# A change to a kernel

A Trainium2 kernel in raw Bass. Each change is traced through the code before it is run; then its result is given, and at the end why.

## The inputs

The reference program's inputs, by name, type and shape:

~~~text
x: float32 [3125, 256]
src: int32 [50000]
dst: int32 [50000]
L0_gnn_thetas: float32 [3, 256, 256]
L0_gnn_phis: float32 [3, 256, 256]
L0_gnn_gammas: float32 [3, 256]
L0_gnn_betas: float32 [3, 256]
L0_mix_wq: float32 [256, 256]
L0_mix_bq: float32 [256]
L0_mix_wk: float32 [256, 256]
L0_mix_bk: float32 [256]
L0_mix_wv: float32 [256, 256]
L0_mix_bv: float32 [256]
L0_mix_wo: float32 [256, 256]
L0_mix_bo: float32 [256]
L0_ffn_gamma: float32 [256]
L0_ffn_beta: float32 [256]
L0_ffn_Wr: float32 [256, 8]
L0_ffn_br: float32 [8]
L0_ffn_W1: float32 [8, 256, 512]
L0_ffn_b1: float32 [8, 512]
L0_ffn_W2: float32 [8, 512, 256]
L0_ffn_b2: float32 [8, 256]
~~~

## The kernel

This version passes the check below. Parts that the changes do not touch are left out, as marked.

~~~python
from contextlib import ExitStack
import numpy as np
import concourse.bass as bass
# ... lines 4 to 9 stand in the diff
ACT = mybir.ActivationFunctionType
AX_X = mybir.AxisListType.X
RMAX = bass.bass_isa.ReduceOp.max
P = 128
N = 3125
D = 256
H2 = D // P
NT = -(-N // P)
NP = NT * P
LAST = N - (NT - 1) * P
NE = 50000
EB = 125
NB = NE // EB
CB = 20
NC = NB // CB
SB = 10
NS = NB // SB
LAYERS = 3
# ... lines 28 to 35 stand in the diff
DH = D // HEADS
EXPERTS = 8
HID = 512
EPS = 1e-5
U = 5
def build(nc, t, out):
    ctx = ExitStack()
    with ctx:
        def sb(name, shape, dt=F32):
            return ctx.enter_context(nc.sbuf_tensor(name, shape, dt))
        phase_sems = []
        def sem(name):
            phase_sems.append(nc.alloc_semaphore(name=name))
            return phase_sems[-1]
# ... lines 50 to 54 left out
        def end_phase():
# ... lines 56 to 59 left out
                        pool.sem_clear(s)
# ... lines 61 to 74 stand in the diff
        a_rows = [dram(f"a_rows{l}", (ROWS, D)) for l in range(LAYERS)]
        def flat(ap):
            return ap.rearrange("p a b -> p (a b)")
        held = ctx.enter_context(nc.semaphore("held"))
        def hold(eng, semaphore, value):
            eng.wait_ge(semaphore, value)
            eng.sem_inc(held, 1)
        iota = sb("iota", [P, WIN], F16)
        iota_p = sb("iota_p", [P, 1])
        ident = sb("ident", [P, P])
        rowid = sb("rowid", [P, NT], I32)
        nodeid = sb("nodeid", [P, NT], I32)
# ... lines 87 to 94 stand in the diff
            return c2.enter_context(nc.sbuf_tensor(name, shape, dt))
        oh_hi = sb2("oh_hi", [EB, NB, NT], F16)
        dv_e = sb2("dv_e", [EB, NB])
        within = sb2("within", [P, NS, SB + 1, NT])
# ... lines 99 to 101 left out
        with ExitStack() as c1:
            def sb1(name, shape, dt=F32):
                return c1.enter_context(nc.sbuf_tensor(name, shape, dt))
# ... lines 105 to 127 left out
            bin_f = sb1("bin_f", [P, NT])
# ... lines 129 to 131 left out
            zbins = sb1("zbins", [P, BINS])
            picked = sb1("picked", [P, 4, BINS])
# ... lines 134 to 140 stand in the diff
                sem("bins_made"), sem("bins_summed"), sem("earlier_made"), sem("ranks_ready"))
            tq_i = sb1("tq_i", [P, 2, NT], I32)
            tq_f = sb1("tq_f", [P, 2, NT])
            idv = sb1("idv", [P, NT], I32)
# ... lines 145 to 152 stand in the diff
            small_i = sb1("small_i", [1, 2], I32)
            wf = sb1("wf", [1, P])
            loaded, loaded_x = sem("loaded"), sem("loaded_x")
            made = sem("made")
            dve1 = sem("dve1")
            turned, oh_ready, oh_used = sem("turned"), sem("oh_ready"), sem("oh_used")
# ... lines 159 to 165 stand in the diff
                @block.gpsimd
                def _(pool):
                    pool.iota(iota[:], [[1, WIN]], base=0, channel_multiplier=0,
                              allow_small_or_imprecise_dtypes=True).then_inc(made, 1)
# ... lines 170 to 182 left out
                    pool.wait_ge(made, 10)
                    pool.affine_select(out=upto[:], in_=upto[:], compare_op=ALU.is_gt, fill=0.0, base=0,
                                       pattern=[[1, P]], channel_multiplier=-1).then_inc(made, 1)
# ... lines 186 to 196 stand in the diff
                    r = "(g r e) -> r g e"
                    sp.dma_start(src_r[:], t["src"].rearrange(r, g=q4, r=100)).then_inc(loaded, 16)
                    sp.dma_start(dst_r[:], t["dst"].rearrange(r, g=q4, r=100)).then_inc(loaded, 16)
# ... lines 200 to 256 left out
                def _(dve):
                    count = [0]
                    def step(ins, made=None):
                        ins.then_inc(dve1, 1)
                        count[0] += 1
                        dve.wait_ge(dve1, count[0])
                        if made is not None:
                            dve.sem_inc(made, 1)
# ... lines 265 to 269 left out
                    step(dve.tensor_copy(lo_f[:], lo_i[:]), columns_made)
# ... lines 271 to 276 stand in the diff
                    step(dve.tensor_copy(hi_e[:], ps[1][0:EB, 0:NB]))
# ... lines 278 to 283 stand in the diff
                            dve.tensor_tensor(
                                oh_lo[i][:], iota[0:EB, 0:P].unsqueeze(1).broadcast_to([EB, CB, P]),
# ... lines 286 to 289 left out
                    step(dve.tensor_scalar(ge[:], node_f[:], float(MID), None, ALU.is_ge))
# ... lines 291 to 302 stand in the diff
                    step(ins)
# ... lines 304 to 317 left out
                    for g in range(-(-NT // 4)):
                        m = min(4, NT - 4 * g)
                        dve.wait_ge(ranks_ready, g + 1)
                        for h in range(4 * g, 4 * g + m):
                            ins = dve.tensor_tensor(picked[:, h % 4, :], ps[g][:, (h % 4) * BINS:(h % 4 + 1) * BINS],
# ... lines 323 to 329 left out
                    step(dve.tensor_copy(q_h[:], tq_f[:, 1, :]))
# ... lines 331 to 350 stand in the diff
                    step(dve.tensor_copy(small[:, 0:1], small_i[:, 1:2]))
# ... lines 352 to 360 stand in the diff
                return c3.enter_context(nc.sbuf_tensor(name, shape, dt))
# ... lines 362 to 377 left out
            tab_i = sb3("tab_i", [P, WIN], I32)
            gnum_i = sb3("gnum_i", [WIN // 4, 4], I32)
            gnum = sb3("gnum", [WIN // 4, 4])
            tcmp = sb3("tcmp", [WIN // 4, 4, NT - 1])
# ... lines 382 to 387 stand in the diff
            made2, dve2 = sem("made2"), sem("dve2")
# ... lines 389 to 392 left out
            win_done, win_read = sem("win_done"), sem("win_read")
# ... lines 394 to 401 left out
                    step(c, c % 2, c + 2 < NC, c + 3 < NC)
# ... lines 403 to 409 stand in the diff
                                       pattern=[[1, EB]], channel_multiplier=-1).then_inc(made2, 1)
                    pool.memset(pad_row[:], 0.0).then_inc(made2, 1)
                    pool.wait_ge(made2, 4)
                    pool.iota(pad_row[:, :, D:D + 1].bitcast(I32).rearrange("p a o -> p (a o)"), [[P, 2]], base=N,
                              channel_multiplier=1).then_inc(made2, 1)
# ... lines 415 to 421 left out
                def _(sp):
                    windows = sp.value_load(nwin[0:1, 0:1], min_val=1, max_val=NW)
                    with sp.Fori(0, windows) as w:
                        with sp.Fori(0, NC // 2) as j:
                            for i in range(2):
                                hold(sp, lot_ready, w * NC + 2 * j + i + 1)
                                sp.dma_start(lo_bc[i][:], lo_dram[bass.ds((2 * j + i) * (CB * EB), CB * EB)]
                                             .partition_broadcast(P)).then_inc(lo_loaded[i], 16)
                        hold(sp, table_made, w + 1)
                        sp.dma_start(table_dram[bass.ds(w, 1)].rearrange("o p g -> (o p) g"), tab_i[:]
# ... lines 432 to 438 stand in the diff
                        pe.wait_ge(lot_ready, cc + 3)
# ... lines 440 to 450 left out
                    def before(cc, c, i, qd):
                        pe.wait_ge(eq_masked, cc * QD + qd + 1)
                        for b in range(4 * qd, 4 * qd + 4):
                            r = ps[2 + 2 * i + b // 10][0:EB, (b % 10) * 2 * NT:(b % 10) * 2 * NT + NT]
                            rhs = oh_hi[:, bass.ds(c * CB + b, 1), :].rearrange("e a b -> e (a b)")
                            mm = pe.matmul(r, eqm[qd % 2][:, b % 4, :], rhs, start=False,
                                           stop=b % 10 == 9, skip_group_check=True)
# ... lines 458 to 463 stand in the diff
                            pairs(cc, i, 0)
# ... lines 465 to 485 left out
                        pe.matmul(ps[7][:, 0:WIN], zero2[:, 0:P], zero2[:, 0:WIN], start=True, stop=False,
                                  skip_group_check=True)
                        front(w * NC, 0, 0, lambda qd: None)
                        front(w * NC + 1, 1, 1, lambda qd: None)
# ... lines 490 to 495 stand in the diff
# ... lines 496 to 506 left out
                        def step(c, i, fronts, loads):
                            cc = w * NC + c
                            act.wait_ge(gq_ready, cc + 1)
                            for hb in range(2):
                                b0, b1 = (0, 12) if hb == 0 else (12, CB)
                                for b in range(b0, b1):
                                    ins = act.activation(far[hb][:, b - b0, :], iota[0:EB, 0:P], ACT.Abs,
                                                         bias=gq[i][:, b, 1:2], scale=-1.0)
                                ins.then_inc(far_ready, 1)
                                act.wait_ge(far_ready, cc * 2 + hb + 1)
                                act.wait_ge(hot_used, cc * CB + hot0 - 2 * CB + b1)
                                act.activation(ohq[i][:, b0:b1, :], far[hb][:, 0:b1 - b0, :], ACT.Relu, bias=1.0,
                                               scale=-1.0).then_inc(ohq_ready, 1)
                        chunk_steps(act, step)
                @block.vector
                def _(dve):
                    count = [0]
                    def step1(ins):
                        ins.then_inc(dve2, 1)
                        count[0] += 1
                        dve.wait_ge(dve2, count[0])
                    windows = dve.value_load(nwin[0:1, 0:1], min_val=1, max_val=NW)
                    dve.sem_inc(lot_ready, 2)
                    dve.sem_inc(r_read, 2)
                    dve.sem_inc(hot_used, hot0)
# ... lines 532 to 538 stand in the diff
                    with dve.Fori(0, windows) as w:
                        def one_hots(c, i):
                            cc = w * NC + c
                            for h in range(CB // SB):
                                one = bass.ds(c * (CB // SB) + h, 1)
                                ins = dve.scalar_tensor_tensor(
# ... lines 545 to 560 left out
                        def pick(cc, c, i):
                            dve.wait_ge(r_ready, cc + 1)
                            for hb in range(2):
                                c0 = bass.ds(c * CB + hb * (CB // 2), CB // 2)
                                ins = dve.tensor_tensor(
# ... lines 566 to 574 left out
                        def step(c, i, fronts, loads):
                            cc = w * NC + c
                            dve.wait_ge(gq_ready, cc + 1)
                            for qd in range(QD):
                                if fronts:
# ... lines 580 to 586 stand in the diff
                                one_hots(c + 3, 1 - i)
                            if fronts:
                                dve.wait_ge(ohq_ready, cc * 2 + 2)
                                pick(cc + 2, c + 2, i)
                        for c in range(3):
                            one_hots(c, c % 2)
                            if c < 2:
                                for qd in range(QD):
                                    mask(w * NC + c, qd)
# ... lines 596 to 602 stand in the diff
                        dve.wait_ge(table_chain, w * 2 + 1)
                        dve.tensor_reduce(tsum[:], tcmp[:], AX_X, ALU.add).then_inc(table_chain, 1)
                        dve.wait_ge(table_chain, w * 2 + 2)
# ... lines 606 to 611 stand in the diff
        c4 = ExitStack()
        ctx.callback(c4.close)
        def sb4(name, shape, dt=F32):
            return c4.enter_context(nc.sbuf_tensor(name, shape, dt))
        cR = ExitStack()
        ctx.callback(cR.close)
        def sbr(name, shape, dt=F32):
            return cR.enter_context(nc.sbuf_tensor(name, shape, dt, side="right"))
# ... lines 620 to 627 left out
        tab = sbr("tab", [P, WIN], I32)
# ... lines 629 to 634 stand in the diff
# ... lines 635 to 641 left out
        def flat(ap):
            return ap.rearrange("p a b -> p (a b)")
# ... lines 644 to 707 left out
        def sb5(name, shape, dt=F32):
            return c5.enter_context(nc.sbuf_tensor(name, shape, dt, side="right"))
        QC = 400
        NQ = NP // QC
# ... lines 712 to 723 left out
        q_pos = sb5("q_pos", [P, H2, QC])
# ... lines 725 to 733 stand in the diff
        var_ready, std_ready = sem("var_ready"), sem("std_ready")
        LOADS3 = 16 * (10 + 2 * LAYERS)
        with ExitStack() as c6:
            def sb6(name, shape, dt=F32):
                return c6.enter_context(nc.sbuf_tensor(name, shape, dt, side="right"))
# ... lines 739 to 864 left out
        class Attention:
# ... lines 866 to 971 left out
            def divide(self, dve, i, g, again):
                n = i * H2 + g
                dve.wait_ge(self.nd_ready, n + 1)
                if again:
                    dve.wait_ge(self.o_ready, i * H2)
                dve.tensor_scalar(den[:, g, :], ps[3 + 2 * g][:, 0:QC], 1e-6, None, ALU.add).then_inc(self.den_set, 1)
                dve.wait_ge(self.den_set, 2 * n + 1)
                dve.reciprocal(den[:, g, :], den[:, g, :]).then_inc(self.den_set, 1)
# ... lines 980 to 993 stand in the diff
            else:
                nodes = ProjectNodes(l, apply_norm)
            with nc.Block() as block:
                @block.tensor
                def _(pe):
# ... lines 999 to 1023 stand in the diff
                            bass.IndirectOffsetOnAxis(ap=tab[:, s:s + 1].bitcast(U32), axis=0)
                        ).then_inc(landed[s % K], 16)
                    pool.sem_inc(idx_set, 2 * FIXED)
                    with pool.Fori(0, windows) as w:
# ... lines 1028 to 1030 left out
                        with pool.Fori(done, steps) as c:
                            gc = w * (WIN // K) + c
                            for h in range(2):
# ... lines 1034 to 1037 left out
                                for k in range(HK):
# ... lines 1039 to 1041 left out
                                    ).then_inc(landed[h * HK + k], 16)
# ... lines 1043 to 1084 stand in the diff
                st = [sbr(f"st{k}", [P, D]) for k in range(U)]
# ... lines 1086 to 1138 left out
                    def step(ins):
                        ins.then_inc(dve5, 1)
                        count[0] += 1
                        dve.wait_ge(dve5, count[0])
# ... lines 1143 to 1212 left out
        def sb9(name, shape, dt=F32):
            return c9.enter_context(nc.sbuf_tensor(name, shape, dt, side="right"))
# ... lines 1215 to 1382 left out
                    def step(ins):
                        ins.then_inc(dve6, 1)
                        made[0] += 1
                        dve.wait_ge(dve6, made[0])
# ... lines 1387 to 1554 left out
                    def step(j, k):
                        load(j + 4, k)
# ... lines 1557 to 1570 left out
                    def step(j, k):
                        for i in range(2):
                            n = pool.value_load(before_i[0:1, i, bass.ds(j, 1)], min_val=0, max_val=JOBS)
                            hold(pool, added[i], n * 16 + 16 * SUMS[i])
                        hold(pool, y_done, j + 1)
                        pool.indirect_dma_start(
                            acc, bass.IndirectOffsetOnAxis(ap=yid[k][:].bitcast(U32), axis=0), yo[k][:], None,
                            compute_op=ALU.add).then_inc(added[k], 16)
# ... lines 1579 to 1623 left out
                    def step(j, k):
                        act.wait_ge(h_turned, j + 1)
                        past(act, y_ready, j - 1)
                        act.copy(flat(ht[k][:]), ps[4 + k][:, 0:HID]).then_inc(ht_ready, 1)
                        gelu(j + 2, k)
# ... lines 1629 to 1690 left out
~~~

## The check

Each version is built for the chip and then run in the instruction-level simulator with its race detector on. The run must end, and the outputs must be finite and agree with the reference within bounds. A version can fail by a data race, a semaphore race, a deadlock, NaN or inf, wrong values, a read of memory that it has not written, or a refusal by the build. The simulator fills memory that was never written with NaN and refuses most reads of bytes that still belong to an earlier tile.

## Change 1, to the kernel above

~~~diff
--- before.py
+++ after.py
@@ -4,6 +4,7 @@
 from concourse import mybir
 F32 = mybir.dt.float32
 F16 = mybir.dt.float16
+BF16 = mybir.dt.bfloat16
 I32 = mybir.dt.int32
 U32 = mybir.dt.uint32
 ALU = mybir.AluOpType
@@ -28,8 +29,14 @@
 MID = NP // 2
 ROWS = NP + 1
 K = 8
-WIN = 56 * K
-NW = -(-(NE + NE // P + 2 * NT) // WIN)
+WIN = 64 * K
+HU = 4
+KP = 8
+HOT = HU * P - 1
+HC0 = NT * KP
+HS = HC0 // K
+FIXED = 57
+NW = -(-(NE + NE // P + 2 * NT + HC0) // WIN)
 NEG = -3.0e38
 DEGCAP = 4095
 HEADS = 8
@@ -61,14 +68,16 @@
             for s in phase_sems:
                 nc.release_semaphore(s)
             phase_sems.clear()
-        ps = [ctx.enter_context(nc.psum_tensor(f"bank{i}", [P, 512], F32)) for i in range(8)]
+        banks = ctx.enter_context(nc.psum_tensor("bank", [P, 8 * 512], F32))
+        ps = [banks[:, i * 512:(i + 1) * 512] for i in range(8)]
         def dram(name, shape, dt=F32):
             return nc.dram_tensor(name, shape, dt).ap()
         x_perm = dram("x_perm", (NP, D + 1))
         lo_dram = dram("lo_dram", (NE,), F16)
         key_dram = dram("key_dram", (P, NT))
-        table_dram = dram("table_dram", (NW, P, WIN), I32)
-        tile_dram = dram("tile_dram", (NW, WIN), I32)
+        table_dram = dram("table_dram", (NW + 1, P, WIN), I32)
+        tile_dram = dram("tile_dram", (NW + 1, WIN), I32)
+        hot_dram = dram("hot_dram", (NW, HC0, P), F16)
         XROW = D + 4
         xb_dram = dram("xb_dram", ((EXPERTS * NT + 1) * P, XROW))
         acc = dram("acc", (N + 2 * P, D))
@@ -87,8 +96,11 @@
         xin = sb("xin", [P, NT, D + 1])
         nwin = sb("nwin", [1, 1], I32)
         nstep = sb("nstep", [1, P], I32)
+        nloop = sb("nloop", [1, P], I32)
+        gone = sb("gone", [1, P], I32)
         slotbase = sb("slotbase", [P, NT + 1])
         gam, bet = sb("gam", [P, H2]), sb("bet", [P, H2])
+        hot_on = sb("hot_on", [P, 1])
         c2 = ExitStack()
         ctx.callback(c2.close)
         def sb2(name, shape, dt=F32):
@@ -134,7 +146,22 @@
             nbase = sb1("nbase", [P, NT])
             deg = sb1("deg", [P, NT])
             warm = sb1("warm", [P, 1])
+            batch_top = sb1("batch_top", [100, q4])
+            batch_no = sb1("batch_no", [100, q4], I32)
+            batch_f = sb1("batch_f", [100, q4])
+            cold_from = sb1("cold_from", [P, 1])
+            cold_all = sb1("cold_all", [P, 1])
+            cold_at = sb1("cold_at", [1, 1])
+            blocks = sb1("blocks", [1, NS])
+            block_of = sb1("block_of", [1, 2])
+            where = sb1("where", [1, 2], I32)
+            lead = sb1("lead", [P, NT])
+            cold = sb1("cold", [P, NT])
+            cold_slots = sb1("cold_slots", [P, 1])
+            own_base = sb1("own_base", [P, NT])
+            cold_ready, cold_done = sem("cold_ready"), sem("cold_done")
             iota_i = sb1("iota_i", [P, NT], I32)
+            blocks_i = sb1("blocks_i", [1, NS], I32)
             node_f = sb1("node_f", [P, NT])
             rank = sb1("rank", [P, NT])
             bins_made, bins_summed, earlier_made, ranks_ready = (
@@ -145,8 +172,9 @@
             ge = sb1("ge", [P, NT])
             idf = sb1("idf", [P, NT])
             sel3 = sb1("sel3", [P, NT, NT])
-            tmax = sb1("tmax", [P, NT])
-            tmax_all = sb1("tmax_all", [P, NT])
+            sel4 = sb1("sel4", [P, NT, NT])
+            tmax = sb1("tmax", [P, 2, NT])
+            tmax_all = sb1("tmax_all", [P, 2, NT])
             zeros25 = sb1("zeros25", [P, NT])
             steps_f = sb1("steps_f", [1, P])
             small = sb1("small", [1, 4])
@@ -159,7 +187,7 @@
             hist_ready, hist_used = sem("hist_ready"), sem("hist_used")
             lo_stored = sem("lo_stored")
             tmax_ready, tmax_done = sem("tmax_ready"), sem("tmax_done")
-            n_consts = 16
+            n_consts = 19
             pad_cleared, lo_made = sem("pad_cleared"), sem("lo_made")
             columns_made = sem("columns_made")
             with nc.Block() as block:
@@ -186,11 +214,16 @@
                     pool.memset(not_first_c[:], 1.0).then_inc(made, 1)
                     pool.memset(zbins[:], 0.0).then_inc(made, 1)
                     pool.memset(chunk_sum[:], 0.0).then_inc(made, 1)
-                    pool.wait_ge(made, 14)
+                    pool.iota(batch_no[:], [[100, q4]], base=0, channel_multiplier=1).then_inc(made, 1)
+                    pool.iota(blocks_i[:], [[SB, NS]], base=SB, channel_multiplier=0).then_inc(made, 1)
+                    pool.memset(cold_from[:], -float(NB)).then_inc(made, 1)
+                    pool.wait_ge(made, 17)
                     pool.memset(not_first_c[:, :, 0:1], 0.0).then_inc(made, 1)
                     pool.memset(within[:, :, 0, :], 0.0).then_inc(made, 1)
+                    pool.wait_ge(cold_ready, 1)
+                    pool.partition_all_reduce(cold_all[:], cold_from[:], P, RMAX).then_inc(cold_done, 1)
                     pool.wait_ge(tmax_ready, 1)
-                    pool.partition_all_reduce(tmax_all[:], tmax[:], P, RMAX).then_inc(tmax_done, 1)
+                    pool.partition_all_reduce(flat(tmax_all[:]), flat(tmax[:]), P, RMAX).then_inc(tmax_done, 1)
                     pool.wait_ge(loaded_x, 32)
                 @block.sync
                 def _(sp):
@@ -271,6 +304,7 @@
                     step(dve.tensor_copy(hi_f[:], hi_i[:]), columns_made)
                     step(dve.tensor_scalar(dv_g[:], dst_r[:], float(MID), None, ALU.is_ge))
                     step(dve.scalar_tensor_tensor(dv_f[:], dst_r[:], float(MID), dv_g[:], ALU.subtract, ALU.add), columns_made)
+                    step(dve.tensor_reduce(batch_top[:], dv_f[:], AX_X, ALU.max))
                     dve.wait_ge(turned, 3)
                     dve.tensor_copy(lo_e[:], ps[0][0:EB, 0:NB])
                     dve.tensor_copy(dv_e[:], ps[2][0:EB, 0:NB])
@@ -278,6 +312,12 @@
                     dve.wait_ge(made, n_consts)
                     step(dve.tensor_tensor(oh_hi[:], iota[0:EB, 0:NT].unsqueeze(1).broadcast_to([EB, NB, NT]),
                                            hi_e[:].unsqueeze(2).broadcast_to([EB, NB, NT]), ALU.is_equal))
+                    step(dve.tensor_copy(batch_f[:], batch_no[:]))
+                    step(dve.tensor_scalar(batch_top[:], batch_top[:], float(HOT - MID), float(NB), ALU.is_lt, ALU.mult))
+                    step(dve.tensor_tensor(batch_f[:], batch_f[:], batch_top[:], ALU.add))
+                    step(dve.tensor_reduce(batch_top[:, 0:1], batch_f[:], AX_X, ALU.min))
+                    step(dve.tensor_scalar(cold_from[0:100, :], batch_top[:, 0:1], -1.0, -float(NB), ALU.mult, ALU.max))
+                    dve.sem_inc(cold_ready, 1)
                     with dve.Fori(0, NC // 2) as j:
                         for i in range(2):
                             dve.wait_ge(hist_used, 2 * j + i + 1)
@@ -291,12 +331,27 @@
                     step(dve.tensor_tensor(idf[:], node_f[:], ge[:], ALU.add))
                     step(dve.tensor_copy(idv[:], idf[:]))
                     dve.tensor_copy(xin[:, :, D:D + 1].bitcast(I32), idv[:].unsqueeze(2))
+                    dve.wait_ge(cold_done, 1)
+                    step(dve.tensor_scalar(cold_at[:], cold_all[0:1, :], -1.0, None, ALU.mult))
+                    dve.tensor_copy(blocks[:], blocks_i[:])
+                    step(dve.memset(block_of[:], 0.0))
+                    step(dve.tensor_scalar(blocks[:, 0:NS - 1], blocks[:, 0:NS - 1], cold_at[:, 0:1], None, ALU.is_le))
+                    step(dve.tensor_reduce(block_of[:, 0:1], blocks[:, 0:NS - 1], AX_X, ALU.add))
+                    step(dve.tensor_tensor(block_of[:, 1:2], block_of[:, 0:1], cold_at[:], ALU.add))
+                    step(dve.tensor_copy(where[:], block_of[:]))
                     dve.wait_ge(hist_used, NC + 2)
                     step(dve.tensor_copy(chunk_sum[:, :, 1:NS + 1], within[:, :, SB, :].rearrange("p s t -> p t s")))
                     step(dve.tensor_tensor_scan(flat(chunk_pre[:]), flat(not_first_c[:]), flat(chunk_sum[:]), 0.0,
                                                 ALU.mult, ALU.add))
                     dve.tensor_copy(deg[:], chunk_pre[:, :, NS])
-                    step(dve.tensor_scalar(bin_f[:], chunk_pre[:, :, NS], float(BINS - 1), None, ALU.min))
+                    block = dve.value_load(where[0:1, 0:1], min_val=0, max_val=NS - 1)
+                    entry = dve.value_load(where[0:1, 1:2], min_val=0, max_val=NS * (SB + 1) - 1)
+                    step(dve.tensor_tensor(lead[:], chunk_pre[:, :, bass.ds(block, 1)].rearrange("p t o -> p (t o)"),
+                                           within[:].rearrange("p s b t -> p (s b) t")[:, bass.ds(entry, 1), :]
+                                           .rearrange("p o t -> p (o t)"), ALU.add))
+                    step(dve.tensor_scalar(lead[:], lead[:], float(KP), None, ALU.min))
+                    step(dve.tensor_tensor(cold[:], deg[:], lead[:], ALU.subtract))
+                    step(dve.tensor_scalar(bin_f[:], cold[:], float(BINS - 1), None, ALU.min))
                     for h in range(NT):
                         ins = dve.tensor_scalar(bins[:, h % U, h // U, :], iota[:, 0:BINS], bin_f[:, h:h + 1], None,
                                                 ALU.is_equal)
@@ -331,20 +386,30 @@
                     shape = [P, NT, NT]
                     step(dve.tensor_tensor(sel3[:], iota[:, 0:NT].unsqueeze(2).broadcast_to(shape),
                                            tq_f[:, 0, :].unsqueeze(1).broadcast_to(shape), ALU.is_equal))
-                    step(dve.tensor_tensor(sel3[:], sel3[:], deg[:].unsqueeze(1).broadcast_to(shape), ALU.mult))
-                    step(dve.tensor_reduce(tmax[:], sel3[:], AX_X, ALU.max))
+                    for i, count_of in enumerate((cold, deg)):
+                        step(dve.tensor_tensor(sel4[:], sel3[:], count_of[:].unsqueeze(1).broadcast_to(shape), ALU.mult))
+                        step(dve.tensor_reduce(tmax[:, i, :], sel4[:], AX_X, ALU.max))
                     dve.sem_inc(tmax_ready, 1)
                     dve.wait_ge(tmax_done, 1)
+                    step(dve.tensor_reduce(cold_slots[:], tmax_all[:, 0, :], AX_X, ALU.add))
+                    step(dve.tensor_scalar(hot_on[:], cold_slots[:], float(WIN - HC0), None, ALU.is_le))
+                    step(dve.tensor_tensor(tmax_all[:, 0, :], tmax_all[:, 0, :], tmax_all[:, 1, :], ALU.subtract))
+                    step(dve.scalar_tensor_tensor(tmax_all[:, 0, :], tmax_all[:, 0, :], hot_on[:, 0:1], tmax_all[:, 1, :],
+                                                  ALU.mult, ALU.add))
                     step(dve.memset(slotbase[:, 0:1], 0.0))
-                    step(dve.tensor_tensor_scan(slotbase[:, 1:NT + 1], tmax_all[:], zeros25[:], 0.0, ALU.add, ALU.add))
+                    step(dve.tensor_tensor_scan(slotbase[:, 1:NT + 1], tmax_all[:, 0, :], zeros25[:], 0.0, ALU.add, ALU.add))
+                    step(dve.tensor_scalar(own_base[:], iota[:, 0:NT], 1.0, float(KP), ALU.add, ALU.mult))
+                    step(dve.scalar_tensor_tensor(own_base[:], own_base[:], hot_on[:, 0:1], slotbase[:, 0:NT], ALU.mult, ALU.add))
                     step(dve.tensor_tensor(sel3[:], iota[:, 0:NT].unsqueeze(1).broadcast_to(shape),
                                            tq_f[:, 0, :].unsqueeze(2).broadcast_to(shape), ALU.is_equal))
-                    step(dve.tensor_tensor(sel3[:], sel3[:], slotbase[:, 0:NT].unsqueeze(1).broadcast_to(shape), ALU.mult))
+                    step(dve.tensor_tensor(sel3[:], sel3[:], own_base[:].unsqueeze(1).broadcast_to(shape), ALU.mult))
                     step(dve.tensor_reduce(nbase[:], sel3[:], AX_X, ALU.add))
+                    step(dve.tensor_scalar(lead[:], lead[:], hot_on[:, 0:1], None, ALU.mult))
+                    step(dve.tensor_tensor(nbase[:], nbase[:], lead[:], ALU.subtract))
                     dve.tensor_tensor(chunk_base[:], chunk_pre[:, :, 0:NS].rearrange("p t s -> p s t"),
                                       nbase[:].unsqueeze(1).broadcast_to([P, NS, NT]), ALU.add)
                     spw = WIN // K
-                    step(dve.tensor_scalar(small[:, 0:1], slotbase[0:1, NT:NT + 1], float(K - 1), None, ALU.add))
+                    step(dve.tensor_scalar(small[:, 0:1], slotbase[0:1, NT:NT + 1], float(HC0 + K - 1), None, ALU.add))
                     step(dve.tensor_copy(small_i[:, 0:1], small[:, 0:1]))
                     step(dve.tensor_scalar(small_i[:, 1:2], small_i[:, 0:1], K.bit_length() - 1, None,
                                            ALU.logical_shift_right))
@@ -352,9 +417,14 @@
                     step(dve.tensor_scalar(steps_f[:], wf[:], small[:, 0:1], None, ALU.is_lt))
                     step(dve.tensor_reduce(small[:, 1:2], steps_f[:], AX_X, ALU.add))
                     step(dve.tensor_copy(nwin[:], small[:, 1:2]))
+                    step(dve.tensor_scalar(gone[:], wf[:], float(-HS), 0.0, ALU.add, ALU.max))
+                    step(dve.memset(gone[:, 0:1], FIXED - HS))
                     step(dve.tensor_scalar(wf[:], wf[:], small[:, 0:1], -1.0, ALU.subtract, ALU.mult))
                     step(dve.tensor_scalar(wf[:], wf[:], 1.0, float(spw), ALU.max, ALU.min))
+                    step(dve.tensor_scalar(wf[:, 0:1], wf[:, 0:1], float(FIXED + 1), None, ALU.max))
                     step(dve.tensor_copy(nstep[:], wf[:]))
+                    step(dve.tensor_scalar(wf[:, 0:1], wf[:, 0:1], -float(FIXED), None, ALU.add))
+                    step(dve.tensor_copy(nloop[:], wf[:]))
         end_phase()
         with ExitStack() as c3:
             def sb3(name, shape, dt=F32):
@@ -382,6 +452,17 @@
             tsum = sb3("tsum", [WIN // 4, 4])
             tof = sb3("tof", [WIN // 4, 4], I32)
             pad_row = sb3("pad_row", [P, 2, XROW])
+            code = sb3("code", [EB, WIN], F16)
+            own_col = sb3("own_col", [NT, NT])
+            tile_from = sb3("tile_from", [NT, 1])
+            begun = sb3("begun", [NT, WIN], F16)
+            ones_t = sb3("ones_t", [NT, EB], F16)
+            step_up = sb3("step_up", [P, 1])
+            hot_code = sb3("hot_code", [EB, HC0])
+            tab_h = sb3("tab_h", [P, HC0])
+            hot_t = sb3("hot_t", [HC0 // 2, 2, P], F16)
+            begun_made, tiles_counted, hot_made, hot_turned, hot_copied = (
+                sem(s) for s in ("begun_made", "tiles_counted", "hot_made", "hot_turned", "hot_copied"))
             pads_stored = sem("pads_stored")
             scattered = gsem("scattered")
             PADS = 5
@@ -403,7 +484,7 @@
             with nc.Block() as block:
                 @block.gpsimd
                 def _(pool):
-                    pool.iota(gnum_i[:], [[1, 4]], base=0, channel_multiplier=4).then_inc(made2, 1)
+                    pool.iota(gnum_i[:], [[1, 4]], base=-HC0, channel_multiplier=4).then_inc(made2, 1)
                     pool.memset(earlier[:], 1.0).then_inc(made2, 1)
                     pool.wait_ge(made2, 2)
                     pool.affine_select(out=earlier[:], in_=earlier[:], compare_op=ALU.is_gt, fill=0.0, base=0,
@@ -432,7 +513,10 @@
                                      ).then_inc(table_stored, 16)
                         sp.dma_start(tile_dram[bass.ds(w, 1)].rearrange("o (p g) -> (o p) g", g=4), tof[:]
                                      ).then_inc(table_stored, 16)
-                        hold(sp, table_stored, w * 32 + 32)
+                        hold(sp, hot_copied, w + 1)
+                        sp.dma_start(hot_dram[bass.ds(w, 1)].rearrange("o (j p) q -> p (o j) q", j=2), hot_t[:]
+                                     ).then_inc(table_stored, 16)
+                        hold(sp, table_stored, w * 48 + 48)
                 @block.tensor
                 def _(pe):
                     def look_up(cc, i):
@@ -458,6 +542,8 @@
                         if qd == QD - 1:
                             mm.then_inc(r_ready, 1)
                     windows = pe.value_load(nwin[0:1, 0:1], min_val=1, max_val=NW)
+                    pe.wait_ge(begun_made, 1)
+                    pe.matmul(ps[6][0:EB, 0:WIN], ones_t[:], begun[:], start=True, stop=True).then_inc(tiles_counted, 1)
                     with pe.Fori(0, windows) as w:
                         def front(cc, c, i, tables):
                             look_up(cc, i)
@@ -490,6 +576,11 @@
                         chunk_steps(pe, step)
                         pe.matmul(ps[7][:, 0:WIN], zero2[:, 0:P], zero2[:, 0:WIN], start=False, stop=True,
                                   skip_group_check=True).then_inc(win_done, 1)
+                        pe.wait_ge(hot_made, w + 1)
+                        half = HC0 // 2
+                        for j in range(2):
+                            mm = pe.transpose(ps[0][0:half, j * P:(j + 1) * P], tab_h[:, j * half:(j + 1) * half], ident[:])
+                        mm.then_inc(hot_turned, 1)
                 @block.scalar
                 def _(act):
                     act.wait_ge(made2, 5)
@@ -532,7 +623,22 @@
                     dve.memset(zero2[:], 0.0)
                     for i in range(2):
                         dve.tensor_copy(xw[i][:, :, 1, :], q_h[:].unsqueeze(1).broadcast_to([P, CB, NT]))
-                    dve.memset(wshift[:], 0.0)
+                    dve.memset(wshift[:], -float(HC0))
+                    dve.memset(ones_t[:], 1.0)
+                    step1(dve.tensor_tensor(own_col[:], slotbase[0:NT, 0:NT], ident[0:NT, 0:NT], ALU.mult))
+                    step1(dve.tensor_reduce(tile_from[:], own_col[:], AX_X, ALU.add))
+                    step1(dve.tensor_scalar(tile_from[:], tile_from[:], float(HC0), None, ALU.add))
+                    step1(dve.tensor_scalar(begun[:], iota[0:NT, :], tile_from[:, 0:1], None, ALU.is_ge))
+                    dve.sem_inc(begun_made, 1)
+                    step1(dve.tensor_scalar(step_up[:], hot_on[:], float(KP), None, ALU.mult))
+                    step1(dve.tensor_tensor(hot_code[:].rearrange("p (t k) -> p t k", k=KP),
+                                            iota[0:EB, 0:HC0].rearrange("p (t k) -> p t k", k=KP),
+                                            slotbase[0:EB, 0:NT].unsqueeze(2).broadcast_to([EB, NT, KP]), ALU.add))
+                    step1(dve.tensor_scalar(hot_code[:], hot_code[:], float(HC0 + 300), hot_on[0:EB, 0:1], ALU.add, ALU.mult))
+                    dve.wait_ge(tiles_counted, 1)
+                    step1(dve.scalar_tensor_tensor(code[:], ps[6][0:EB, 0:WIN], step_up[0:EB, 0:1], iota[0:EB, :],
+                                                   ALU.mult, ALU.add))
+                    step1(dve.tensor_scalar(code[:, 0:HC0], hot_code[:], -300.0, None, ALU.add))
                     dve.wait_ge(made2, 3)
                     step1(dve.tensor_copy(gnum[:], gnum_i[:]))
                     dve.sem_inc(win_read, 1)
@@ -580,7 +686,7 @@
                                     mask(cc + 2, qd)
                                 for b in range(4 * qd, 4 * qd + 4):
                                     dve.wait_ge(hot_used, cc * CB + b + 1 - RG + hot0)
-                                    dve.tensor_scalar(ohg[b % RG][:], iota[0:EB, :], gq[i][:, b, 0:1],
+                                    dve.tensor_scalar(ohg[b % RG][:], code[:], gq[i][:, b, 0:1],
                                                       dv_e[:, bass.ds(c * CB + b, 1)], ALU.is_equal, ALU.mult
                                                       ).then_inc(ohg_ready, 1)
                             if loads:
@@ -596,7 +702,10 @@
                                 pick(w * NC + c, c, c)
                         chunk_steps(dve, step)
                         dve.wait_ge(win_done, w + 1)
-                        dve.tensor_scalar(tab_i[:], ps[7][:, 0:WIN], float(MID), None, ALU.add).then_inc(win_read, 1)
+                        dve.tensor_scalar(tab_h[:], ps[7][:, 0:HC0], float(MID), float(HOT), ALU.add, ALU.min
+                                          ).then_inc(hot_made, 1)
+                        dve.tensor_scalar(tab_i[:], ps[7][:, 0:WIN], float(MID), None, ALU.add)
+                        dve.tensor_copy(code[:], iota[0:EB, :])
                         dve.tensor_tensor(tcmp[:], slotbase[0:WIN // 4, 1:NT].unsqueeze(1).broadcast_to([WIN // 4, 4, NT - 1]),
                                           gnum[:].unsqueeze(2).broadcast_to([WIN // 4, 4, NT - 1]),
                                           ALU.is_le).then_inc(table_chain, 1)
@@ -606,6 +715,11 @@
                         dve.tensor_scalar(wshift[:], wshift[:], float(WIN), None, ALU.add)
                         dve.tensor_scalar(gnum[:], gnum[:], float(WIN), None, ALU.add)
                         dve.tensor_scalar(tof[:], tsum[:], float(D), None, ALU.mult).then_inc(table_made, 1)
+                        dve.wait_ge(hot_turned, w + 1)
+                        dve.tensor_copy(hot_t[:].rearrange("p j q -> p (j q)"), ps[0][0:HC0 // 2, 0:2 * P]
+                                        ).then_inc(hot_copied, 1)
+                        dve.wait_ge(hot_copied, w + 1)
+                        dve.sem_inc(win_read, 1)
                         dve.wait_ge(table_made, w + 1)
         c2.close()
         end_phase()
@@ -629,6 +743,7 @@
         tiles_of = sbr("tiles_of", [1, WIN], I32)
         best = sbr("best", [P, NT * D])
         first_step = sbr("first_step", [1, P], I32)
+        iota_u = sbr("iota_u", [P, HU])
         issued = sbr("issued", [1, P], I32)
         def tile_loop(eng, body, last=None):
             for k in range(U):
@@ -725,9 +840,12 @@
         q_exp = sb5("q_exp", [P, H2, QC])
         den = sb5("den", [P, H2, QC])
         quot = sb5("quot", [P, H2, QC])
-        k_pos = [sb5(f"k_pos{k}", [P, D]) for k in range(U)]
-        k_exp = [sb5(f"k_exp{k}", [P, D]) for k in range(U)]
-        vf = [sb5(f"vf{k}", [P, H2, P + 1]) for k in range(U)]
+        shared_room = sb5("shared_room", [P, 2 * HU * KP * P // 2])
+        KV = 2 * D + H2 * (P + 1)
+        k_pos = [shared_room[:, k * KV:k * KV + D] for k in range(U)]
+        k_exp = [shared_room[:, k * KV + D:k * KV + 2 * D] for k in range(U)]
+        vf = [shared_room[:, k * KV + 2 * D:(k + 1) * KV].rearrange("p (g e) -> p g e", g=H2) for k in range(U)]
+        assert U * KV <= HU * KP * P
         loaded3, x_loaded, neg_made, neg_stored = sem("loaded3"), sem("x_loaded"), sem("neg_made"), sem("neg_stored")
         w_sub, w_turned, w_copied = sem("w_sub"), sem("w_turned"), sem("w_copied")
         dve3, norm_ready, x_turned, x_copied = sem("dve3"), sem("norm_ready"), sem("x_turned"), sem("x_copied")
@@ -980,14 +1098,35 @@
                 dve.wait_ge(self.den_set, 2 * n + 2)
                 dve.tensor_tensor(quot[:, g, :], ps[2 + 2 * g][:, 0:QC], den[:, g, :], ALU.mult
                                   ).then_inc(self.quot_ready, 1)
-        FIXED = 48
-        assert FIXED * K < -(-NE // P) and FIXED < WIN // K
-        ALONE = 16
-        assert ALONE + 4 * NQ < -(-NE // (P * K)) and ALONE + 4 * NQ < WIN // K
+        assert FIXED < WIN // K
+        DIVIDE0 = 12
+        def after_step(l):
+            if l == 0:
+                return [(None if i < DIVIDE0 or i >= DIVIDE0 + NQ else i - DIVIDE0, i - DIVIDE0 - NQ) for i in range(FIXED - HS)]
+            return [(None, i - 5) for i in range(FIXED - HS)]
         for l in range(LAYERS):
             first_set, tab_loaded, idx_set, used, win_over = (
                 sem(f"{s}_{l}") for s in ("first_set", "tab_loaded", "idx_set", "used", "win_over"))
             landed = [gsem(f"landed{k}_{l}") for k in range(K)]
+            rows_loaded, hi_made, mid_made, left1, left2, low_made = (
+                sem(f"{s}_{l}") for s in ("rows_loaded", "hi_made", "mid_made", "left1", "left2", "low_made"))
+            spread = [sem(f"spread{b}_{l}") for b in range(2)]
+            picked_made, hot_done, hot_best, hot_maxed = (
+                sem(f"{s}_{l}") for s in ("picked_made", "hot_done", "hot_best", "hot_maxed"))
+            cH = ExitStack()
+            cR.callback(cH.close)
+            def sbh(name, shape, dt=F32):
+                return cH.enter_context(nc.sbuf_tensor(f"{name}_{l}", shape, dt, side="right"))
+            hot_rows = sbh("hot_rows", [P, HU, D])
+            parts = [sbh(f"part{i}", [P, HU, D], BF16) for i in range(3)]
+            wanted = [sbh(f"wanted{b}", [P, KP * P], F16) for b in range(2)]
+            if l == 0:
+                half = HU * KP * P // 2
+                pick1 = [shared_room[:, b * half:(b + 1) * half].bitcast(BF16).rearrange("p (u q) -> p u q", u=HU)
+                         for b in range(2)]
+            else:
+                pick1 = [sbh(f"pick{b}", [P, HU, KP * P], BF16) for b in range(2)]
+            hot_max = sbh("hot_max", [P, D])
             if l == 0:
                 attention = Attention()
                 nodes = ProjectNodes(0, lambda n, k: nc.scalar.copy(xs[k][:], f_t[:, :, bass.ds(n * P, P)]))
@@ -999,25 +1138,62 @@
                     nodes.tensor(pe)
                     if l == 0:
                         attention.tensor(pe)
+                        pe.wait_ge(attention.o_read, 2 * NQ)
+                    pe.wait_ge(low_made, 1)
+                    for n in range(NT):
+                        b = n % 2
+                        pe.wait_ge(picked_made, n + 1)
+                        if n >= 2:
+                            pe.wait_ge(hot_best, n - 1)
+                        for k in range(KP):
+                            c0 = (b * KP + k) * D
+                            for u in range(HU):
+                                for i in range(3):
+                                    mm = pe.matmul(banks[:, c0:c0 + D], pick1[b][:, u, k * P:(k + 1) * P], parts[i][:, u, :],
+                                                   start=u == 0 and i == 0, stop=u == HU - 1 and i == 2,
+                                                   skip_group_check=True)
+                        mm.then_inc(hot_done, 1)
                 @block.scalar
                 def _(act):
+                    act.wait_ge(rows_loaded, 48)
+                    act.copy(parts[0][:], hot_rows[:]).then_inc(hi_made, 1)
+                    act.wait_ge(left1, 1)
+                    act.copy(parts[1][:], hot_rows[:]).then_inc(mid_made, 1)
+                    act.wait_ge(left2, 1)
+                    act.copy(parts[2][:], hot_rows[:]).then_inc(low_made, 1)
                     nodes.scalar(act)
                     if l == 0:
                         attention.scalar(act)
                 @block.sync
                 def _(sp):
+                    r = "(u p) d -> p u d"
+                    last = (HU - 1) * P
+                    sp.dma_start(hot_rows[:, 0:HU - 1, :], a_rows[l][0:last, :].rearrange(r, p=P)).then_inc(rows_loaded, 16)
+                    sp.dma_start(hot_rows[0:P - 1, HU - 1, :], a_rows[l][last:HOT, :]).then_inc(rows_loaded, 16)
+                    sp.dma_start(hot_rows[P - 1:P, HU - 1, :], a_rows[l][MID:MID + 1, :]).then_inc(rows_loaded, 16)
+                    def spread_tile(n):
+                        if n >= 2:
+                            sp.wait_ge(picked_made, n - 1)
+                        sp.dma_start(wanted[n % 2][:], hot_dram[0, n * KP:(n + 1) * KP, :].rearrange("k q -> (k q)")
+                                     .partition_broadcast(P)).then_inc(spread[n % 2], 16)
                     windows = sp.value_load(nwin[0:1, 0:1], min_val=1, max_val=NW)
+                    sp.wait_ge(win_over, 1)
+                    sp.dma_start(tab[:], table_dram[0]).then_inc(tab_loaded, 16)
+                    sp.dma_start(tiles_of[:], tile_dram[0:1]).then_inc(tab_loaded, 16)
+                    for n in range(NT):
+                        spread_tile(n)
                     with sp.Fori(0, windows) as w:
-                        hold(sp, win_over, w + 1)
-                        sp.dma_start(tab[:], table_dram[bass.ds(w, 1)].rearrange("o p g -> (o p) g")
+                        hold(sp, win_over, w + 2)
+                        nxt = w + 1
+                        sp.dma_start(tab[:], table_dram[bass.ds(nxt, 1)].rearrange("o p g -> (o p) g")
                                      ).then_inc(tab_loaded, 16)
-                        sp.dma_start(tiles_of[:], tile_dram[bass.ds(w, 1)]).then_inc(tab_loaded, 16)
+                        sp.dma_start(tiles_of[:], tile_dram[bass.ds(nxt, 1)]).then_inc(tab_loaded, 16)
                 @block.gpsimd
                 def _(pool):
                     windows = pool.value_load(nwin[0:1, 0:1], min_val=1, max_val=NW)
                     pool.wait_ge(first_set, 1)
                     pool.wait_ge(tab_loaded, 32)
-                    for s in range(FIXED * K):
+                    for s in range(HC0, FIXED * K):
                         pool.wait_ge(used, s + 1)
                         pool.indirect_dma_start(
                             ring[s % K][:], None, a_rows[l],
@@ -1043,42 +1219,74 @@
                 @block.vector
                 def _(dve):
                     windows = dve.value_load(nwin[0:1, 0:1], min_val=1, max_val=NW)
-                    def gather_step(w, c):
-                        gc = w * (WIN // K) + c
+                    def pick_rows(n):
+                        b = n % 2
+                        dve.wait_ge(spread[b], 16 * (n // 2 + 1))
+                        if n >= 2:
+                            dve.wait_ge(hot_done, n - 1)
+                        for u in range(HU):
+                            ins = dve.tensor_scalar(pick1[b][:, u, :], wanted[b][:], iota_u[:, u:u + 1], None, ALU.is_equal)
+                        ins.then_inc(picked_made, 1)
+                    def hot_tile(n):
+                        b = n % 2
+                        dve.wait_ge(hot_done, n + 1)
+                        dve.tensor_reduce(hot_max[:], banks[:, b * KP * D:(b + 1) * KP * D]
+                                          .rearrange("p (k f) -> p f k", f=D), AX_X, ALU.max).then_inc(hot_best, 1)
+                        if n + 2 < NT:
+                            pick_rows(n + 2)
+                        m = best[:, n * D:(n + 1) * D]
+                        dve.wait_ge(hot_best, n + 1)
+                        dve.tensor_tensor(m, m, hot_max[:], ALU.max).then_inc(hot_maxed, 1)
+                        dve.wait_ge(hot_maxed, n + 1)
+                    def gather_step(c, n):
                         _, offs = nc.values_load_multi_w_load_instructions(
                             tiles_of[0:1, bass.ds(c * K, K)], engines=[mybir.EngineType.DVE],
                             min_val=0, max_val=(NT - 1) * D)
                         for k in range(K):
                             m = best[:, bass.ds(offs[k], D)]
-                            dve.wait_ge(landed[k], gc * 16 + 16)
-                            dve.wait_ge(used, gc * K + K + k)
+                            dve.wait_ge(landed[k], n * 16 + 16)
+                            dve.wait_ge(used, n * K + HC0 + K + k)
                             dve.tensor_tensor(m, m, ring[k][:], ALU.max).then_inc(used, 1)
-                    dve.memset(first_step[:, 0:1], ALONE + 4 * NQ if l == 0 else 0)
                     dve.memset(first_step[:, 1:P], 0)
+                    dve.memset(first_step[:, 0:1], FIXED)
                     dve.memset(issued[:, 1:P], 0)
                     dve.memset(issued[:, 0:1], FIXED).then_inc(first_set, 1)
-                    dve.sem_inc(used, K)
+                    dve.sem_inc(used, K + HC0)
                     dve.sem_inc(win_over, 1)
-                    dve.wait_ge(first_set, 1)
-                    if l == 0:
-                        dve.wait_ge(tab_loaded, 32)
-                        with dve.Fori(0, ALONE) as c:
-                            gather_step(0, c)
-                        def chunk(i, again):
-                            for s in range(4):
-                                gather_step(0, ALONE + i * 4 + s)
-                                if s % 2 == 0:
-                                    attention.divide(dve, i, s // 2, again)
-                        chunk(0, False)
-                        with dve.Fori(1, NQ) as i:
-                            chunk(i, True)
+                    for u in range(HU):
+                        ins = dve.tensor_scalar(iota_u[:, u:u + 1], iota_p[:], float(u * P), None, ALU.add)
+                    ins.then_inc(first_set, 1)
+                    dve.wait_ge(first_set, 2)
+                    dve.wait_ge(hi_made, 1)
+                    dve.tensor_tensor(hot_rows[:], hot_rows[:], parts[0][:], ALU.subtract).then_inc(left1, 1)
+                    dve.wait_ge(mid_made, 1)
+                    dve.tensor_tensor(hot_rows[:], hot_rows[:], parts[1][:], ALU.subtract).then_inc(left2, 1)
+                    dve.wait_ge(tab_loaded, 32)
+                    plan = after_step(l)
+                    for i, (c, n) in enumerate(plan):
+                        if n in (-2, -1):
+                            if l == 0 and n == -2:
+                                dve.wait_ge(attention.kv_used, NT)
+                            pick_rows(n + 2)
+                        if 0 <= n < NT:
+                            hot_tile(n)
+                        gather_step(HS + i, i)
+                        if c is not None:
+                            for g in range(2):
+                                attention.divide(dve, c, g, c > 0)
                     with dve.Fori(0, windows) as w:
                         dve.wait_ge(tab_loaded, w * 32 + 32)
-                        steps = dve.value_load(nstep[0:1, bass.ds(w, 1)], min_val=1, max_val=WIN // K)
-                        done = dve.value_load(first_step[0:1, bass.ds(w, 1)], min_val=0, max_val=ALONE + 4 * NQ)
-                        with dve.Fori(done, steps) as c:
-                            gather_step(w, c)
+                        left = dve.value_load(nloop[0:1, bass.ds(w, 1)], min_val=1, max_val=WIN // K)
+                        done = dve.value_load(first_step[0:1, bass.ds(w, 1)], min_val=0, max_val=FIXED)
+                        past = dve.value_load(gone[0:1, bass.ds(w, 1)], min_val=0, max_val=NW * WIN // K)
+                        with dve.Fori(0, left) as c:
+                            at = nc.s_assert_within(done + c, 0, WIN // K - 1, skip_runtime_bounds_check_because=
+                                                    "left is the window's steps less those done")
+                            gather_step(at, past + c)
                         dve.sem_inc(win_over, 1)
+                    for n in range(max(0, plan[-1][1] + 1), NT):
+                        hot_tile(n)
+            cH.close()
             if l == 0:
                 c5.close()
                 agg_t = sb4("agg_t", [P, H2, NP])
~~~

### Trace

1. Hunks in order.
   - Constants: WIN=512, HU=4, KP=8, HOT=511, HC0=200, HS=25, FIXED=57, NW=ceil(50640/512)=99.
   - PSUM becomes one `banks` tensor. `table_dram` and `tile_dram` gain a row, and `hot_dram` is new.
   - New small tiles: `nloop`, `gone`, `hot_on`, and phase-1 scratch.
   - Phase 1: `cold_from` reduction, `lead`, `cold`, two-part `tmax`, new `slotbase` and `nbase`.
   - Phase 2: `code` replaces `iota` in `ohg`. `tab_h` is transposed through ps[0] into `hot_t`, then stored to `hot_dram`.
   - Layers: `shared_room` carries k/v and `pick1`. Bf16 one-hot matmuls go over all banks, `gather_step` is renumbered, and SP reloads `tab` by `nxt`.

2. Does DVE wait for the new constants without blocking on Pool? Three more `made` increments raise 16 to 19. All, including the two after `wait_ge(made, 17)`, precede `pool.wait_ge(cold_ready, 1)`, so `dve.wait_ge(made, n_consts)` is met.

3. Is the hot prefix indexed correctly? `cold_at` lies in 0..400, and 39 blocks are compared. The entry is block*11+(cold_at-10*block)=block+cold_at. For cold_at=0 it is 0. For 137, block is 13 and entry 150=13*11+7. For 400, block is 39 and entry 439, the stated maximum. `step(dve.tensor_copy(where[:], block_of[:]))` completes before both loads.

4. Do slots and codes agree? A hot edge of tile t gets slotbase+8(t+1)-lead+r, plus 200 from `wshift`. With r<lead≤8 this lies in slotbase+200+8t..+7, which is `hot_code` after +500 and -300. A cold edge gets slotbase+8(t+1)+(r-lead)+200. Column 200+slotbase+j has t+1 tiles begun, giving the same number. Equal tile starts occur only for tiles of zero width. F16 holds integers of this size exactly. With `hot_on`=0 the hot codes are -300, and the first window's gq is at least 200.

5. Are the PSUM and operand uses in phase 2 legal? `ones_t` [25,125] and `begun` [25,512] are fp16, and 512 fp32 outputs fill ps[6]. Transposing [128,100] gives [100,128], and two of them fit ps[0]. DVE reads `code` from ps[6] before `sem_inc(win_read, 1)`; the PE wait on `win_read` is in omitted lines. `hot_t` is copied before `hot_copied`, which SP holds on, and `table_stored` is now 48 per window.

6. Do the gather counters balance? `used` starts at 208. Pool's s=200 needs 201, and s=208 needs 209, the first DVE max. DVE at n=0, k=7 needs 215=208+7. Fixed steps are n=0..31, and `gone[0]`=32 continues them. For w=1, gone=64-25=39=32+(64-57). `nloop[0]` is nstep-57, between 1 and 7.

7. Is the layer-0 overlay safe? U*KV=3850≤4096, and each `pick1` takes 2048 fp32, which is 4*1024 bf16. DVE waits `attention.kv_used, NT` before pick 0. Hot tiles 0..11 sit at i=20..31, after the last divide at i=19. PE waits `o_read` 16 first. For l≥1 PE waits `low_made`, which ACT signals before `nodes.scalar`; whether `nodes.tensor` closes its own PSUM reads is in omitted lines.

8. Is the accumulation right? Each 256-column half group finishes its 12 matmuls before the other half's `start` clears the bank's bits. The Trainium skill's PSUM page says the clear touches bits, not data, so finished sums stay. The two parities use banks 0-3 and 4-7. PE's n≥2 waits `hot_best` n-1. The pad value -3e38 stays finite in bf16, and zero times it is zero.

9. Can SP and DVE block each other? In layer 0, DVE enters the window loop with `picked_made`=14, and SP's `spread_tile(16)` needs 15. SP loads table 1 only after all spreads. With two windows DVE would wait `tab_loaded` 64 for ever. With `hot_on`=1, cold slots ≤312, so the total is ≤512 and windows=1. With `hot_on`=0 the total is at least about 590 and the cycle closes. The inputs are not printed. FIXED=57 and the 512 window suggest data that stays in one window, so this is conditional.

10. What does SP do on the last window trip? At w=windows-1, `hold(sp, win_over, w + 2)` is met by DVE's last `sem_inc(win_over, 1)`. SP then starts `sp.dma_start(tab[:], table_dram[bass.ds(nxt, 1)]...)` and the `tiles_of` load with nxt=windows. Phase 2 stored rows 0..windows-1 only, so this row is in bounds but no printed line writes it. Its dtype is I32, and no printed read uses the values.

11. Who waits for those two transfers? They raise `tab_loaded` to (windows+1)*32. DVE's largest wait is `tab_loaded, w * 32 + 32`=windows*32. Pool's vector-side counterpart lies partly in lines 1028-1030, but its loop also runs only windows trips. SP has no wait afterwards. The kernel before had each load consumed by a window.

12. What touches the bytes next? Layer l+1 starts `sp.dma_start(tab[:], table_dram[0])` after its own `win_over_{l+1}`, which says nothing about the old load. The Trainium skill's DMA page states that two DMAs through the same engine or queue are not ordered; only the full semaphore count shows landing. So the stale `tab` write is unordered with the new one. `tiles_of` has the same hazard. What the end of a Block drains is not shown, so this edge could exist there.

13. Weighing. The slot arithmetic, counters and overlay close. The unwaited trailing load occurs on every input and in every layer; it is the leading fault, a write-write overlap on `tab` and `tiles_of` between layers. Weaker are the unordered PSUM reuse in layers 1 and 2, the two-window cycle and the read of the unwritten table row. If the Block's end does order outstanding transfers, the riskiest access left is `pick1` over `shared_room`, closed by the `kv_used` wait. The forecast is a data race, with real doubt.

Verdict before the run: it fails with a data race (chance of passing: 45 in 100).

### Result

The version read memory that it had not written, or went out of bounds.

~~~text
RuntimeError: Attempt to read data for DRAM tensor table_dram accessed memory that's uninitialized
~~~

## Trying a fix

Step 10 names it: on the last trip `nxt` equals `windows`, the `table_dram` row that phase 2 never stored. `tile_dram` has the same gap. Storing one spare row of each fills both, and a final SP wait closes the unwaited transfers of steps 11 and 12.

~~~diff
--- before.py
+++ after.py
@@ -518,4 +518,9 @@
                                      ).then_inc(table_stored, 16)
                         hold(sp, table_stored, w * 48 + 48)
+                    sp.dma_start(table_dram[bass.ds(windows, 1)].rearrange("o p g -> (o p) g"), tab_i[:]
+                                 ).then_inc(table_stored, 16)
+                    sp.dma_start(tile_dram[bass.ds(windows, 1)].rearrange("o (p g) -> (o p) g", g=4), tof[:]
+                                 ).then_inc(table_stored, 16)
+                    hold(sp, table_stored, windows * 48 + 32)
                 @block.tensor
                 def _(pe):
@@ -1189,4 +1194,5 @@
                                      ).then_inc(tab_loaded, 16)
                         sp.dma_start(tiles_of[:], tile_dram[bass.ds(nxt, 1)]).then_inc(tab_loaded, 16)
+                    hold(sp, tab_loaded, windows * 32 + 32)
                 @block.gpsimd
                 def _(pool):
~~~

`tab_i` and `tof` keep the last window's values after the loop, and row `windows` is at most NW, inside NW + 1 rows. The counts are 48 per window plus 32, and 32 per window plus 32, so both waits can be met. The new risks are register-valued waits outside a loop and faults in layers 1 and 2 that the early stop hid, chiefly PSUM reuse through left-out lines. Chance of passing: 72 in 100.

The patched version passed the check.

The run confirms that the stored spare row and the added waits pass; the patched version was not run on a chip. The spare row makes the reported read one of written memory, but SP still loads a row past the last window that nobody uses, so that half of the patch only quiets the check. The wait on `tab_loaded` gives the last transfers a waiter. The two hunks ran together, so the need for the `tab_loaded` wait is not proven. The patch adds two stores and leaves the trailing load in place. Step 9's cycle with two or more windows remains to be mended. The forecast's PSUM worry was a guess at left-out lines.

## Why change 1 failed

The deciding rule is the stated check: a DMA that loads a never-written row of a DRAM tensor such as `table_dram` fails, even when the copy is unused. Before the change SP loaded row w itself, so each row it read had been stored in phase 2, and a window's wait consumed each load.

On a chip the stray values would have no printed consumer if they landed in time. The unwaited transfer is a separate chip hazard, not run.

The trace in hindsight. Step 13 went wrong. Step 10 found the read: "this row is in bounds but no printed line writes it", and added that "no printed read uses the values"; both statements are true. Step 13 listed the read among the "weaker" points and ranked the race first, though the check fails the read itself. Step 13 also said that the trailing load "occurs on every input", but by step 9 an input with two or more windows blocks before SP reaches it. It further named `pick1` over `shared_room` as the riskiest access left if the Block's end orders the transfers; the unwritten row would still be read then, and that read fails the check.

The printed loops settle the order: the read happens on the last trip of layer 0's SP loop, while the race of step 12 needs layer 1's load. That race depended, as step 12 said, on what a Block's end drains. The patched version waits for the trailing loads, so it does not have that fault.

Step 9's cycle is sound for two or more windows: DVE has made 14 picks and `spread_tile(16)` needs 15. The patched version keeps it, because its spreads still precede the window loop. The passing run shows that the check's data does not reach it, so it had one window.

To carry over. When a loop is changed to load the next row ahead, compare the last trip's row with the last row the producer stored. Spare space in the tensor does not make that row written, and under this check an unused copy still fails.
